# A change to a kernel

A Trainium2 kernel in Tile. Each change is traced through the code before it is run; then its result is given, and at the end why.

## The inputs

From the reference program:

~~~python
kernel_name = 'mk_conv_preact_d4_conv_nhwc192_a2f46e'
~~~

The reference program's inputs, by name, type and shape:

~~~text
x: float32 [8, 56, 56, 192]
L0_conv_p_w: float32 [576, 192]
L0_conv_p_b: float32 [576]
L0_conv_q_w: float32 [576, 192]
L0_conv_q_b: float32 [576]
L0_conv_v_w: float32 [576, 192]
L0_conv_v_b: float32 [576]
L0_conv_o_w: float32 [192, 576]
L0_conv_o_b: float32 [192]
L0_conv_slope: float32 [1, 576]
L0_conv_t1_w0: float32 [32, 1]
L0_conv_t1_b0: float32 [32]
L0_conv_t1_ws: float32 [3, 32, 32]
L0_conv_t1_bs: float32 [3, 32]
L0_conv_t1_wo: float32 [576, 32]
L0_conv_t1_bo: float32 [576]
L0_conv_t2_w0: float32 [32, 1]
L0_conv_t2_b0: float32 [32]
L0_conv_t2_ws: float32 [3, 32, 32]
L0_conv_t2_bs: float32 [3, 32]
L0_conv_t2_wo: float32 [576, 32]
L0_conv_t2_bo: float32 [576]
L1_conv_Wv: float32 [192, 192]
L1_conv_Wa: float32 [192, 486]
L1_conv_ba: float32 [486]
L1_conv_Wp: float32 [192, 192]
L1_conv_bp: float32 [192]
L2_conv_W_uv: float32 [192, 896]
L2_conv_b_uv: float32 [896]
L2_conv_gq_g: float32 [128]
L2_conv_gq_b: float32 [128]
L2_conv_gk_g: float32 [128]
L2_conv_gk_b: float32 [128]
L2_conv_lq_g: float32 [128]
L2_conv_lq_b: float32 [128]
L2_conv_lk_g: float32 [128]
L2_conv_lk_b: float32 [128]
L2_conv_rel_bias: float32 [225]
L2_conv_W_proj: float32 [384, 192]
L2_conv_b_proj: float32 [192]
L3_conv_A: float32 [192, 192]
L3_conv_Bv: float32 [192]
L3_conv_Cv: float32 [192]
L3_conv_Dv: float32 [192]
L3_conv_res_scale: float32 [1]
~~~

## The kernel

This version passes the check below. Parts that the changes do not touch are left out, as marked.

~~~python
from contextlib import ExitStack
import numpy as np
import concourse.bass as bass
import concourse.tile as tile
from concourse import mybir
F32 = mybir.dt.float32
AF = mybir.ActivationFunctionType
ALU = mybir.AluOpType
AX = mybir.AxisListType
PSUM = bass.MemoryType.PSUM
DRAM = bass.MemoryType.DRAM
C = 192
CP = 96
H = 56
HW = H * H
EPS = 1e-5
class Ctx:
    def __init__(self, tc):
        self.tc, self.nc, self.n = tc, tc.nc, 0
    def tile(self, pool, shape, tag, bufs=None):
        self.n += 1
        kw = {} if bufs is None else {"bufs": bufs}
        return pool.tile(list(shape), F32, tag=tag, name=f"{tag}_{self.n}", **kw)
def dma_queue(nc, i):
    return (nc.sync, nc.scalar)[i % 2]
class GroupNorm:
    def __init__(self, cx, es, gmat):
        self.cx = cx
        nc = cx.nc
        pool = es.enter_context(cx.tc.tile_pool(name="gn_c", bufs=1))
        self.g = cx.tile(pool, [CP, CP], "gmat")
        nc.sync.dma_start(self.g, gmat)
        self.eps = cx.tile(pool, [CP, 1], "eps")
        nc.vector.memset(self.eps, EPS)
        self.small = es.enter_context(cx.tc.tile_pool(name="gn_s", bufs=2))
    def __call__(self, xt, psum, tag="gn"):
        cx, nc = self.cx, self.cx.nc
        rstd = cx.tile(self.small, [CP, 2], "rstd")
        nbias = cx.tile(self.small, [CP, 2], "nbias")
        st = cx.tile(self.small, [CP, 2, 7, 6], "st")
        mv = cx.tile(self.small, [CP, 2, 2], "mv")
        for k in range(2):
            for j in range(7):
                nc.vector.bn_stats(st[:, k, j, :], xt[:, k, j * 448 : (j + 1) * 448])
            nc.vector.bn_aggr(mv[:, k, :], st[:, k, :, :].rearrange("p a b -> p (a b)"))
        mean = cx.tile(self.small, [CP, 2], "mean")
        nc.vector.tensor_copy(mean, mv[:, :, 0])
        gm = cx.tile(psum, [CP, 2], tag)
        nc.tensor.matmul(gm, self.g, mean, start=True, stop=True)
        gms = cx.tile(self.small, [CP, 2], "gms")
        nc.vector.tensor_copy(gms, gm)
        dev = cx.tile(self.small, [CP, 2], "dev")
        nc.vector.tensor_tensor(dev, mean, gms, ALU.subtract)
        nc.vector.tensor_tensor(dev, dev, dev, ALU.mult)
        nc.vector.tensor_tensor(dev, dev, mv[:, :, 1], ALU.add)
        gv = cx.tile(psum, [CP, 2], tag)
        nc.tensor.matmul(gv, self.g, dev, start=True, stop=True)
        sd = cx.tile(self.small, [CP, 2], "sd")
        nc.scalar.activation(sd, gv, AF.Sqrt, bias=self.eps)
        nc.vector.reciprocal(rstd, sd)
        nc.vector.scalar_tensor_tensor(nbias, gms, -1.0, rstd, ALU.mult, ALU.mult)
# ... lines 62 to 261 stand in the diff
    v[111] = 0.0
# ... lines 263 to 280 stand in the diff
            f"{t}_w0": i[f"{p}{t}_w0"].reshape(32, 1),
            f"{t}_b0": i[f"{p}{t}_b0"].reshape(32, 1),
# ... lines 283 to 289 stand in the diff
    return bass.AP(ap.tensor, ap.offset, [list(ap.ap[0]), *(list(d) for d in dims)])
def layer1(cx, xin, xout, w, consts):
    tc, nc = cx.tc, cx.nc
    B = len(xin)
    HD, KK, HEADS = 32, 9, 6
    N = 28
    NX = 14
    NG = 8
    NT, NR = 7, 4
    TW = NR * N
    NP = NX * KK
    W1 = H + 1
    HK = HEADS * KK
    scale = 0.25 * HD ** (-0.5)
    with ExitStack() as es:
        gn = GroupNorm(cx, es, consts["gmat"])
        cp = es.enter_context(tc.tile_pool(name="l1c", bufs=1))
        dp = es.enter_context(tc.tile_pool(name="l1d", bufs=3, space=DRAM))
        wv = cx.tile(cp, [CP, 2, C], "wv")
        nc.sync.dma_start(wv, w["Wv"].rearrange("(k p) c -> p k c", p=CP))
        wa = cx.tile(cp, [CP + 1, 2, KK * HK], "wa")
        nc.scalar.dma_start(wa[0:CP], w["Wa"].rearrange("(k p) c -> p k c", p=CP))
        nc.scalar.dma_start(wa[CP : CP + 1, 0], w["ba"])
        wp = cx.tile(cp, [CP, 2, C], "wp")
        nc.sync.dma_start(wp, w["Wp"].rearrange("(k p) c -> p k c", p=CP))
        bp = cx.tile(cp, [CP, 2], "bp")
        nc.scalar.dma_start(bp, w["bp"])
        xcs = [cx.tile(cp, [CP, 2, 2 * NR, N, KK], f"xc{i}") for i in range(2)]
        for xc in xcs:
            nc.vector.memset(xc[:, :, :, 0, :], 0.0)
        pools = [cx.tile(cp, [CP + 1, 2, 2 * NR, N], f"pool{i}") for i in range(2)]
        for pool4 in pools:
            nc.vector.memset(pool4[CP : CP + 1, 0], 4.0)
        bds = [cx.tile(cp, [NP, NG, NX, HK], f"bd{i}") for i in range(2)]
        for bd in bds:
            nc.gpsimd.memset(bd, 0.0)
        xp = es.enter_context(tc.tile_pool(name="l1x", bufs=2))
        wk = es.enter_context(tc.tile_pool(name="l1w", bufs=2))
        ps = es.enter_context(tc.tile_pool(name="l1p", bufs=2, space=PSUM))
        def load(b):
            xt = cx.tile(xp, [CP, 2, HW], "xt")
            for k in range(2):
                nc.sync.dma_start(xt[:, k], xin[b][:, k])
            return xt
        def patches(c):
            b, t0, nt, _ = chunks[c]
            xc, pool4 = xcs[c % 2], pools[c % 2]
            xt, (rstd, nbias) = xts[b], norms[b]
            y0, ny = NR * t0, NR * nt
            if t0 == 0:
                nc.gpsimd.memset(xc[:, :, 0, :, 0:3], 0.0)
            for k in range(2):
                s, o = rstd[:, k : k + 1], nbias[:, k : k + 1]
                v = xt[:, k].rearrange("p (y x) -> p y x", x=H)
                for q in range(KK):
                    i, j = divmod(q, 3)
# ... lines 346 to 348 left out
                    src = v[:, row : row + 2 * (ny - ry) - 1 : 2, x0 : x0 + 2 * (N - rx) - 1 : 2]
                    dst = xc[:, k, ry:ny, rx:, q]
                    if k == 0:
                        nc.scalar.activation(dst, src, AF.Identity, bias=o, scale=s)
                    else:
                        affine(nc.vector, dst, src, s, o)
                acc = pool4[0:CP, k, 0:ny]
                p = [xc[:, k, 0:ny, :, q] for q in (4, 5, 7, 8)]
                nc.gpsimd.tensor_tensor(acc, p[0], p[1], ALU.add)
                nc.gpsimd.tensor_tensor(acc, acc, p[2], ALU.add)
                nc.gpsimd.tensor_tensor(acc, acc, p[3], ALU.add)
        def attention(n):
            c, r0 = place[n]
            pool4 = pools[c % 2]
            pa = cx.tile(ps, [TW, HK, KK], "b")
            for k in range(2):
                nk = CP + 1 - k
                nc.tensor.matmul(
                    pa,
                    pool4[0:nk, k, r0 : r0 + NR, :],
                    wa[0:nk, k, :],
# ... lines 370 to 372 left out
            shape = [TW, HK, KK]
            top = cx.tile(wk, [TW, HK], "top")
            nc.vector.tensor_reduce(top, pa, AX.X, ALU.max)
            at = cx.tile(wk, shape, "at")
            nc.vector.tensor_tensor(at, pa, top.unsqueeze(2).to_broadcast(shape), ALU.subtract)
            nc.scalar.activation(at, at, AF.Exp, scale=scale)
            den = cx.tile(wk, [TW, HK], "den")
            nc.vector.tensor_reduce(den, at, AX.X, ALU.add)
            nc.vector.reciprocal(den, den)
            aq = cx.tile(wk, [TW, KK, HK], "aq")
            nc.vector.tensor_tensor(
                aq.rearrange("n q f -> n f q"), at, den.unsqueeze(2).to_broadcast(shape), ALU.mult
            )
            ad = cx.tile(dp, [TW, KK, HK], "ad")
            nc.sync.dma_start(ad, aq)
            return ad
        def spread(n, ad):
            bd = bds[n % 2]
            av = ad.rearrange("(g x) q f -> x q g f", x=NX)
            for x in range(NX):
                nc.sync.dma_start(bd[x * KK : (x + 1) * KK, :, x, :], av[x])
        def values(n):
            c, r0 = place[n]
            xc = xcs[c % 2]
            v = cx.tile(wk, [NP, NG, C], "v")
            for r in range(NR):
                pv = cx.tile(ps, [NP, 2, C], "v")
                for u in range(2):
                    for k in range(2):
                        nc.tensor.matmul(
                            pv[:, u, :],
                            xc[:, k, r0 + r, u * NX : (u + 1) * NX, :],
# ... lines 405 to 408 left out
                nc.scalar.copy(v[:, 2 * r : 2 * r + 2, :], pv)
            return v
        def attend(n, v, before):
            bd = bds[n % 2]
            now = [cx.tile(ps, [CP, 8, W1], f"y{c}") for c in range(2)]
            for g in range(NG):
                r, half = divmod(g, 2)
                x0 = N * half
                parts = []
                if r:
                    parts.append((now, 2 * r - 1, 0, 3))
                else:
                    parts.append((now, 0, 1, 2))
                    if before is not None:
                        parts.append((before, 7, 0, 1))
                for banks, row, i0, ni in parts:
                    for c in range(2):
                        for j0, nj in ((0, 2), (2, 1)):
                            for u in range(3):
                                h = 3 * c + u
                                rows = slice(u * HD, (u + 1) * HD)
                                nc.tensor.matmul(
                                    sub(banks[c][rows, row, x0 + j0 :], (2, NX), (W1, ni), (1, nj)),
                                    v[:, g, h * HD : (h + 1) * HD],
                                    sub(bd[:, g, 0, h * KK + 3 * i0 + j0 :], (HK, NX), (3, ni), (1, nj)),
                                    start=(g == 0 and banks is now and j0 == 0),
                                    stop=True,
                                    skip_group_check=True,
                                )
            return now
        def fold(xt, t, banks):
            ys = cx.tile(wk, [CP, 2, 8, H], "ys")
            for c in range(2):
                nc.scalar.copy(ys[:, c], banks[c][:, :, 1:])
            for m in range(2):
                pf = cx.tile(ps, [CP, 8 * H], "b")
                for k in range(2):
                    nc.tensor.matmul(
                        pf, wp[:, k, m * CP : (m + 1) * CP], ys[:, k], start=(k == 0), stop=(k == 1)
                    )
                xv = xt[:, m, t * 8 * H : (t + 1) * 8 * H]
                nc.vector.scalar_tensor_tensor(xv, pf, bp[:, m : m + 1], xv, ALU.add, ALU.add)
        def store(b, xt):
# ... lines 452 to 467 left out
        banks = None
        for n, (b, t) in enumerate(strips):
# ... lines 470 to 483 left out
            banks = now
# ... lines 485 to 497 left out
def layer2(cx, xin, xout, w, consts):
    tc, nc = cx.tc, cx.nc
    B = len(xin)
    E, S, WT = 384, 128, 64
    NCH = (HW + 127) // 128
    UNITS = [(4 * u, min(4, NCH - 4 * u)) for u in range((NCH + 3) // 4)]
    with ExitStack() as es:
        gn = GroupNorm(cx, es, consts["gmat"])
        cp = es.enter_context(tc.tile_pool(name="l2c", bufs=1))
        dp = es.enter_context(tc.tile_pool(name="l2d", bufs=1, space=DRAM))
# ... lines 508 to 510 left out
        def load(pool, b):
            xt = cx.tile(pool, [CP, 2, HW], "xt")
            for k in range(2):
                nc.sync.dma_start(xt[:, k], xin[b][:, k])
            return xt
        def normalize(b, xt, xw):
            for k in range(2):
                s, o = norms[:, b, 0, k : k + 1], norms[:, b, 1, k : k + 1]
                for r in range(7):
                    src = xt[:, k, r * 448 : (r + 1) * 448].rearrange("p (i v j) -> p v i j", i=8, j=8)
                    dst = xw[0:CP, k, r * 448 : (r + 1) * 448].rearrange("p (v i j) -> p v i j", i=8, j=8)
                    if r % 2:
                        nc.scalar.activation(dst, src, AF.Identity, bias=o, scale=s)
                    else:
                        affine(nc.vector, dst, src, s, o)
        with ExitStack() as ps1:
            c1 = ps1.enter_context(tc.tile_pool(name="l2c1", bufs=1))
            xp = ps1.enter_context(tc.tile_pool(name="l2x1", bufs=2))
            wk = ps1.enter_context(tc.tile_pool(name="l2w1", bufs=3))
            psa = ps1.enter_context(tc.tile_pool(name="l2a1", bufs=3, space=PSUM))
            psk = ps1.enter_context(tc.tile_pool(name="l2k1", bufs=1, space=PSUM))
# ... lines 532 to 602 left out
        c2 = es.enter_context(tc.tile_pool(name="l2c2", bufs=1))
        psb = es.enter_context(tc.tile_pool(name="l2b", bufs=8, space=PSUM))
# ... lines 605 to 614 left out
        bias = cx.tile(c2, [128, WT], "bias")
# ... lines 616 to 624 left out
        tables = []
        with tc.tile_pool(name="l2t", bufs=1) as tp:
# ... lines 627 to 643 left out
        xp = es.enter_context(tc.tile_pool(name="l2x", bufs=2))
        wp = es.enter_context(tc.tile_pool(name="l2xw", bufs=1))
        wk = es.enter_context(tc.tile_pool(name="l2w", bufs=2))
        n_unit = 0
        xt = load(xp, 0)
# ... lines 649 to 777 left out
def layer3(cx, xin, xout, w, consts):
    tc, nc = cx.tc, cx.nc
    B = len(xin)
    G = 2 if B % 2 == 0 else 1
    NS = G * H + G
    with ExitStack() as es:
        gn = GroupNorm(cx, es, consts["gmat"])
        cp = es.enter_context(tc.tile_pool(name="l3c", bufs=1))
# ... lines 786 to 793 left out
        bv, cv = vec[:, 0, :], vec[:, 1, :]
        xp = es.enter_context(tc.tile_pool(name="l3x", bufs=2))
        hp = es.enter_context(tc.tile_pool(name="l3h", bufs=1))
        wk = es.enter_context(tc.tile_pool(name="l3w", bufs=2))
        psc = es.enter_context(tc.tile_pool(name="l3p", bufs=3, space=PSUM))
        psg = es.enter_context(tc.tile_pool(name="l3g", bufs=2, space=PSUM))
        def load(g):
            xt = cx.tile(xp, [CP, 2, G, HW], "xt")
            for i in range(G):
                for k in range(2):
                    nc.sync.dma_start(xt[:, k, i], xin[g * G + i][:, k])
            return xt
# ... lines 806 to 829 left out
        def step(h, t):
            ps = cx.tile(psc, [CP, 2, NS], "h")
            for m in range(2):
                for k in range(2):
                    nc.tensor.matmul(
                        ps[:, m, :],
                        am[:, k, m * CP : (m + 1) * CP],
                        h[:, k, t - 1, :],
                        start=(k == 0),
                        stop=(k == 1),
                    )
            nc.vector.tensor_tensor(h[:, :, t, :], ps, h[:, :, t, :], ALU.add)
# ... lines 842 to 857 left out
        xt = load(0)
        for g in range(B // G):
            nxt = load(g + 1) if g + 1 < B // G else None
            hh = cx.tile(hp, [CP, 2, H, NS], "hh")
# ... lines 862 to 877 left out
    cx = Ctx(tc)
    B = d["x"].shape[0]
    with ExitStack() as es:
        dp = es.enter_context(tc.tile_pool(name="mid", bufs=1, space=DRAM))
# ... lines 882 to 884 left out
        ims.append([out[b] for b in range(B)])
# ... lines 886 to 892 left out
    B = x.shape[0]
# ... lines 894 to 915 left out
~~~

## The check

Each version is built for the chip and then run in the instruction-level simulator with its race detector on. The run must end, and the outputs must be finite and agree with the reference within bounds. A version can fail by a data race, a semaphore race, a deadlock, NaN or inf, wrong values, a read of memory that it has not written, or a refusal by the build. The simulator fills memory that was never written with NaN and refuses most reads of bytes that still belong to an earlier tile. Tile gives a tile its slot at its first write; tiles of one tag take their slots in the order in which the code first writes them, while other ready work may be reordered; a deadlock over slots is found when the kernel is built.

## Change 1, to the kernel above

~~~diff
--- before.py
+++ after.py
@@ -62,200 +62,469 @@
         return rstd, nbias
 def affine(eng, out, in_, scale, bias):
     eng.tensor_scalar(out, in_, scale, bias, ALU.mult, ALU.add)
+CA, CB = 128, 64
+HH, HQ = H // 2, HW // 2
+def image_dma(queue, dram, xa, xb, store=False):
+    parts = [(xa[0:CP], dram[:, 0]), (xa[CP:CA], dram[0 : CA - CP, 1])]
+    for h in range(2):
+        parts.append((xb[h * CB : (h + 1) * CB], dram[CA - CP :, 1, h * HQ : (h + 1) * HQ]))
+    for s, d in parts:
+        if store:
+            queue.dma_start(d, s)
+        else:
+            queue.dma_start(s, d)
+def sub(ap, *dims):
+    return bass.AP(ap.tensor, ap.offset, [list(ap.ap[0]), *(list(d) for d in dims)])
+class GroupNormSplit:
+    def __init__(self, cx, es, gmat):
+        self.cx = cx
+        nc = cx.nc
+        pool = es.enter_context(cx.tc.tile_pool(name="gs_c", bufs=1))
+        self.g = cx.tile(pool, [128, 2, 2, 128], "gmat")
+        nc.sync.dma_start(self.g, gmat)
+        self.eps = cx.tile(pool, [128, 1], "eps")
+        nc.vector.memset(self.eps, EPS)
+        self.small = es.enter_context(cx.tc.tile_pool(name="gs_s", bufs=2))
+    def spread(self, psum, tag, v):
+        nc = self.cx.nc
+        ps = self.cx.tile(psum, [128, 2], tag)
+        for m in range(2):
+            for k in range(2):
+                nc.tensor.matmul(
+                    ps[:, m : m + 1], self.g[:, k, m, :], v[:, k : k + 1], start=(k == 0), stop=(k == 1)
+                )
+        return ps
+    def __call__(self, xa, xb, psum, tag):
+        cx, nc = self.cx, self.cx.nc
+        mv = cx.tile(self.small, [128, 2, 2], "mv")
+        for k, (x, n) in enumerate(((xa, 7), (xb, 4))):
+            st = cx.tile(self.small, [128, n, 6], f"st{k}")
+            w = x.shape[-1] // n
+            for j in range(n):
+                nc.vector.bn_stats(st[:, j, :], x[:, j * w : (j + 1) * w])
+            nc.vector.bn_aggr(mv[:, k, :], st.rearrange("p a b -> p (a b)"))
+        mean = cx.tile(self.small, [128, 2], "mean")
+        nc.vector.tensor_copy(mean, mv[:, :, 0])
+        gms = cx.tile(self.small, [128, 2], "gms")
+        nc.vector.tensor_copy(gms, self.spread(psum, tag, mean))
+        dev = cx.tile(self.small, [128, 2], "dev")
+        nc.vector.tensor_tensor(dev, mean, gms, ALU.subtract)
+        nc.vector.tensor_tensor(dev, dev, dev, ALU.mult)
+        nc.vector.tensor_tensor(dev, dev, mv[:, :, 1], ALU.add)
+        sd = cx.tile(self.small, [128, 2], "sd")
+        nc.scalar.activation(sd, self.spread(psum, tag, dev), AF.Sqrt, bias=self.eps)
+        rstd = cx.tile(self.small, [128, 2], "rstd")
+        nc.vector.reciprocal(rstd, sd)
+        nbias = cx.tile(self.small, [128, 2], "nbias")
+        nc.vector.scalar_tensor_tensor(nbias, gms, -1.0, rstd, ALU.mult, ALU.mult)
+        return rstd, nbias
 def layer0(cx, xin, xout, w, consts):
     tc, nc = cx.tc, cx.nc
     B = len(xin)
-    D1, NDC = 576, 6
+    NS, DS = 9, 64
+    NC = 5
     NP = 112
+    T2, T1 = slice(0, H), slice(64, 64 + H)
     with ExitStack() as es:
-        gn = GroupNorm(cx, es, consts["gmat"])
+        gn = GroupNormSplit(cx, es, w["gmat"])
         cp = es.enter_context(tc.tile_pool(name="l0c", bufs=1))
         dp = es.enter_context(tc.tile_pool(name="l0d", bufs=1, space=DRAM))
-        ident = cx.tile(cp, [H, H], "ident")
-        nc.sync.dma_start(ident, consts["ident"][0:H, 0:H])
-        toep = []
+        np_ = es.enter_context(tc.tile_pool(name="l0n", bufs=2))
+        tp = es.enter_context(tc.tile_pool(name="l0t", bufs=2))
+        wk = es.enter_context(tc.tile_pool(name="l0w", bufs=2))
+        ps1 = es.enter_context(tc.tile_pool(name="l0a", bufs=4, space=PSUM))
+        ps2 = es.enter_context(tc.tile_pool(name="l0b", bufs=2, space=PSUM))
+        def load_raw(b):
+            xa, xb = cx.tile(np_, [CA, HW], "xa"), cx.tile(np_, [128, HQ], "xb")
+            image_dma(nc.sync, xin[b], xa, xb)
+            return xa, xb
+        first = load_raw(0)
+        ident = cx.tile(cp, [128, 128], "ident")
+        nc.sync.dma_start(ident, consts["ident"])
+        wqv = [cx.tile(cp, [128, 9, 128], f"wqv{k}") for k in range(2)]
+        wp = [cx.tile(cp, [128, NC, 128], f"wp{k}") for k in range(2)]
+        for k in range(2):
+            nc.scalar.dma_start(wqv[k], w[f"w_qv{k}"])
+        bqv = cx.tile(cp, [128, 9], "bqv")
+        nc.scalar.dma_start(bqv, w["b_qv"])
+        eds = []
         with ExitStack() as pes:
             pp = pes.enter_context(tc.tile_pool(name="l0p", bufs=1))
-            pps = pes.enter_context(tc.tile_pool(name="l0pp", bufs=2, space=PSUM))
             rpe = cx.tile(pp, [32, NP], "rpe")
             nc.sync.dma_start(rpe, consts["rpe"])
-            sl = cx.tile(pp, [CP, NDC], "sl")
+            sl = cx.tile(pp, [DS, NS], "sl")
             nc.sync.dma_start(sl, w["slope"])
             nc.vector.tensor_scalar(sl, sl, 0.0, 1.0, ALU.max, ALU.min)
             nc.vector.tensor_scalar(sl, sl, 1.0 - 0.95, 0.95, ALU.mult, ALU.add)
-            decay = cx.tile(pp, [CP, NDC, NP], "decay")
+            decay = cx.tile(pp, [DS, NP, NS], "decay")
             nc.vector.memset(decay, 1.0)
-            nc.vector.tensor_copy(decay[:, :, 56], sl)
-            nc.vector.tensor_copy(decay[:, :, 54], sl)
+            nc.vector.tensor_copy(decay[:, 56, :], sl)
+            nc.vector.tensor_copy(decay[:, 54, :], sl)
             n = 1
             while n < 55:
                 m = min(n, 55 - n)
-                for dc in range(NDC):
-                    by = decay[:, dc, 55 + n : 56 + n]
-                    nc.vector.tensor_scalar(
-                        decay[:, dc, 56 + n : 56 + n + m], decay[:, dc, 56 : 56 + m], by, None, ALU.mult
-                    )
-                    nc.vector.tensor_scalar(
-                        decay[:, dc, 55 - n - m : 55 - n], decay[:, dc, 55 - m : 55], by, None, ALU.mult
-                    )
+                by = decay[:, 55 + n : 56 + n, :].to_broadcast([DS, m, NS])
+                nc.vector.tensor_tensor(
+                    decay[:, 56 + n : 56 + n + m, :], decay[:, 56 : 56 + m, :], by, ALU.mult
+                )
+                nc.vector.tensor_tensor(
+                    decay[:, 55 - n - m : 55 - n, :], decay[:, 55 - m : 55, :], by, ALU.mult
+                )
                 n += m
             for t in (1, 2):
-                w0 = cx.tile(pp, [32, 1], f"w0{t}")
-                b0 = cx.tile(pp, [32, 1], f"b0{t}")
-                ws = cx.tile(pp, [32, 3, 32], f"ws{t}")
-                bs = cx.tile(pp, [32, 3], f"bs{t}")
-                wo = cx.tile(pp, [32, D1], f"wo{t}")
-                bo = cx.tile(pp, [CP, NDC], f"bo{t}")
+                w0 = cx.tile(pp, [32, 1], "mw0")
+                b0 = cx.tile(pp, [32, 1], "mb0")
+                ws = cx.tile(pp, [32, 3, 32], "mws")
+                bs = cx.tile(pp, [32, 3], "mbs")
+                wo = cx.tile(pp, [32, NS * DS], "mwo")
+                bo = cx.tile(pp, [DS, NS], "mbo")
                 for i, (dst, name) in enumerate(
                     ((w0, "w0"), (b0, "b0"), (ws, "ws"), (bs, "bs"), (wo, "wo"), (bo, "bo"))
                 ):
                     dma_queue(nc, i).dma_start(dst, w[f"t{t}_{name}"])
-                hh = cx.tile(pp, [32, NP], f"h{t}", bufs=2)
+                hh = cx.tile(pp, [32, NP], "mh", bufs=2)
                 affine(nc.vector, hh, rpe, w0, b0)
                 nc.vector.tensor_scalar(hh, hh, 0.0, None, ALU.max)
                 for i in range(3):
-                    ps = cx.tile(pps, [32, NP], "mlp")
+                    ps = cx.tile(ps1, [32, NP], "b")
                     nc.tensor.matmul(ps, ws[:, i, :], hh, start=True, stop=True)
-                    hh = cx.tile(pp, [32, NP], f"h{t}", bufs=2)
+                    hh = cx.tile(pp, [32, NP], "mh", bufs=2)
                     nc.vector.tensor_scalar(hh, ps, bs[:, i : i + 1], 0.0, ALU.add, ALU.max)
-                e = cx.tile(pp, [CP, NDC, NP], f"e{t}")
-                for dc in range(NDC):
-                    ps = cx.tile(pps, [CP, NP], "mlpo")
-                    nc.tensor.matmul(ps, wo[:, dc * CP : (dc + 1) * CP], hh, start=True, stop=True)
+                e = cx.tile(pp, [DS, NS, NP], f"e{t}")
+                for s in range(NS):
+                    ps = cx.tile(ps1, [DS, NP], "b")
+                    nc.tensor.matmul(ps, wo[:, s * DS : (s + 1) * DS], hh, start=True, stop=True)
                     nc.vector.scalar_tensor_tensor(
-                        e[:, dc, :], ps, bo[:, dc : dc + 1], decay[:, dc, :], ALU.add, ALU.mult
+                        e[:, s, :], ps, bo[:, s : s + 1], decay[:, :, s], ALU.add, ALU.mult
                     )
-                ed = cx.tile(dp, [CP, NDC, NP], f"ed{t}")
-                nc.sync.dma_start(ed, e)
-                tx = cx.tile(dp, [H, NDC, CP, H], f"tx{t}")
-                for j in range(H):
-                    dma_queue(nc, j).dma_start(
-                        tx[j], ed[:, :, 55 - j : 111 - j].rearrange("p k i -> k p i")
+                ed = cx.tile(dp, [NS * DS + 1, NP], f"ed{t}")
+                nc.sync.dma_start(ed[0 : NS * DS].rearrange("(s d) o -> d s o", d=DS), e)
+                nc.sync.dma_start(ed[NS * DS :], e[0:1, 0, :])
+                eds.append(ed)
+        xp = es.enter_context(tc.tile_pool(name="l0x", bufs=1))
+        tables = [cx.tile(dp, [2, H, DS, H], f"tt{s}") for s in range(NS)]
+        for k in range(2):
+            nc.scalar.dma_start(wp[k], w[f"w_p{k}"])
+        bp = cx.tile(cp, [128, NC], "bp")
+        nc.scalar.dma_start(bp, w["b_p"])
+        wo = cx.tile(cp, [128, NC, C], "wo")
+        nc.scalar.dma_start(wo, w["w_o"])
+        bo = cx.tile(cp, [128, 2], "bo")
+        nc.scalar.dma_start(bo, w["b_o"])
+        qv = cx.tile(cp, [128, H, 120], "qv")
+        nc.vector.memset(qv[:, :, H:64], 0.0)
+        qq = cx.tile(cp, [120, DS, H], "qq")
+        for _ in range(4):
+            z = cx.tile(ps1, [128, 512], "b")
+            nc.vector.memset(z, 0.0)
+        def normalize(xa, xb):
+            rstd, nbias = gn(xa, xb, ps1, "b")
+            for k, x in enumerate((xa, xb)):
+                affine(nc.vector, x, x, rstd[:, k : k + 1], nbias[:, k : k + 1])
+        def toeplitz(b, s):
+            tt = cx.tile(tp, [120, DS, H], "tt")
+            if b:
+                for r, rows in enumerate((T2, T1)):
+                    nc.sync.dma_start(tt[rows], tables[s][r])
+                return tt
+            n = DS // 4
+            for u in range(4):
+                st = cx.tile(wk, [120, n, NP], "st", bufs=1)
+                for r, rows in enumerate((T2, T1)):
+                    ed = eds[1 - r]
+                    at = ed.offset + (s * DS + u * n) * NP
+                    src = bass.AP(ed.tensor, at, [[1, H], [1, n * NP]])
+                    nc.sync.dma_start(st[rows].rearrange("p d o -> p (d o)"), src)
+                    nc.gpsimd.tensor_copy(tt[rows, u * n : (u + 1) * n, :], st[rows, :, 0:H])
+            for r, rows in enumerate((T2, T1)):
+                nc.sync.dma_start(tables[s][r], tt[rows])
+            return tt
+        def project(xn, c, g):
+            n = 7 * H
+            sqv = []
+            tail = c == NC - 1
+            def gates(m):
+                j = 2 * c + m
+                ps = cx.tile(ps2, [128, 2, 512], "c")
+                for h in range(2):
+                    at = h * HQ + g * n
+                    nc.tensor.matmul(
+                        ps[:, h, 0:n], wqv[0][:, j, :], xn[0][:, at : at + n], start=True, stop=False
                     )
-                toep.append(tx)
-        wqv = cx.tile(cp, [CP + 1, 2, NDC, C], "wqv")
-        nc.sync.dma_start(wqv[0:CP], w["w_qv"].rearrange("(k p) c d -> p k c d", p=CP))
-        nc.scalar.dma_start(wqv[CP : CP + 1, 0], w["b_qv"])
-        wp = cx.tile(cp, [CP, 2, D1], "wp")
-        nc.sync.dma_start(wp, w["w_p"].rearrange("(k p) d -> p k d", p=CP))
-        bp = cx.tile(cp, [CP, NDC], "bp")
-        nc.scalar.dma_start(bp, w["b_p"])
-        wo = cx.tile(cp, [CP, NDC, C], "wo")
-        nc.scalar.dma_start(wo, w["w_o"].rearrange("(k p) c -> p k c", p=CP))
-        bo = cx.tile(cp, [CP, 2], "bo")
-        nc.scalar.dma_start(bo, w["b_o"])
-        xs = cx.tile(cp, [CP + 1, 2, H, 120], "xs")
-        nc.vector.memset(xs[:, :, :, H:64], 0.0)
-        nc.vector.memset(xs[CP : CP + 1, 0, :, 0:H], 1.0)
-        nc.vector.memset(xs[CP : CP + 1, 0, :, 64:120], 1.0)
-        lt = cx.tile(cp, [120, CP, H], "lt")
-        rt = cx.tile(cp, [120, CP, H], "rt")
-        nc.gpsimd.memset(lt[32:64], 0.0)
-        nc.gpsimd.memset(rt[32:64], 0.0)
-        ot = cx.tile(cp, [H, H, CP], "ot")
-        xp = es.enter_context(tc.tile_pool(name="l0x", bufs=2))
-        wk = es.enter_context(tc.tile_pool(name="l0w", bufs=2))
-        psa = es.enter_context(tc.tile_pool(name="l0a", bufs=2, space=PSUM))
-        psb = es.enter_context(tc.tile_pool(name="l0b", bufs=4, space=PSUM))
-        def load(b):
-            xt = cx.tile(xp, [CP, 2, HW], "xt")
+                for h in range(2):
+                    rows = slice(h * CB, (h + 1) * CB)
+                    nc.tensor.matmul(
+                        ps[:, h, 0:n], wqv[1][rows, j, :], xn[1][rows, g * n : (g + 1) * n],
+                        start=False, stop=True,
+                    )
+                if tail:
+                    for i, name in enumerate("qv"):
+                        t = cx.tile(wk, [128, 2, n], f"s{name}")
+                        rows = slice(i * DS, (i + 1) * DS)
+                        nc.scalar.activation(
+                            t[0:DS], ps[rows, :, 0:n], AF.Silu, bias=bqv[rows, j : j + 1]
+                        )
+                        sqv.append(t[0:DS])
+                else:
+                    t = cx.tile(wk, [128, 2, n], "sq" if m == 0 else "sv")
+                    nc.scalar.activation(t, ps[:, :, 0:n], AF.Silu, bias=bqv[:, j : j + 1])
+                    sqv.append(t)
+                if len(sqv) == 2:
+                    multiply()
+            def multiply():
+                rows = slice(0, DS if tail else 128)
+                nc.vector.tensor_tensor(
+                    sub(qv[rows, 7 * g :, 64 + H - 1 :], (HH * 120, 2), (120, 7), (-1, H)),
+                    *(t.rearrange("p u (h w) -> p u h w", w=H) for t in sqv), ALU.mult,
+                )
+                for u in range(2):
+                    eng = nc.vector if g == 3 and u else nc.gpsimd
+                    eng.tensor_tensor(
+                        sub(qv[rows, :, H - 1 - 7 * g - HH * u :], (120, H), (-1, 7)),
+                        *(t[:, u].rearrange("p (h w) -> p w h", w=H) for t in sqv), ALU.mult,
+                    )
+            return [lambda m=m: gates(m) for m in range(1 if tail else 2)]
+        def turn(s, k, ps=None):
+            e = s % 2 * DS
+            ps = cx.tile(ps1, [120, DS, 8], "b") if ps is None else ps
+            for i in range(8):
+                nc.tensor.transpose(
+                    ps[:, :, i], qv[e : e + DS, 8 * k + i, :], ident[e : e + DS, e : e + DS]
+                )
+            return lambda: keep(k, ps)
+        def keep(k, ps):
+            dst = qq[:, :, 8 * k : 8 * k + 8]
+            if k % 2:
+                nc.scalar.copy(dst, ps)
+            else:
+                nc.vector.tensor_copy(dst, ps)
+        def ahead(s):
+            ps = cx.tile(ps2, [128, 2, 512], "c")
             for k in range(2):
-                nc.sync.dma_start(xt[:, k], xin[b][:, k])
-            return xt
-        def normalize(xt):
-            rstd, nbias = gn(xt, psb, "b")
-            for k in range(2):
-                v = xt[:, k].rearrange("p (h w) -> p h w", w=H)
-                s, o = rstd[:, k : k + 1], nbias[:, k : k + 1]
-                affine(nc.vector, xs[0:CP, k, :, 64:120], v, s, o)
-                nc.scalar.activation(
-                    xs[0:CP, k, :, 0:H].rearrange("p w h -> p h w"), v, AF.Identity, bias=o, scale=s
+                kept.append(turn(s, k, ps[0:120, k].rearrange("p (d i) -> p d i", i=8)))
+        def convolve(s, tt, ot, between):
+            tail = s == NS - 1
+            for r in range(2 if tail else 1):
+                banks = [cx.tile(ps1, [128, 8, H], "b") for _ in range(4)]
+                def product(rows, k, v, u, first):
+                    d = (r * 32 if tail else u * 32) + 8 * k + v
+                    a, b = (qq, tt) if rows is T2 else (tt, qq)
+                    nc.tensor.matmul(
+                        banks[k][u * 64 : u * 64 + H, v, :], a[rows, d, :], b[rows, d, :],
+                        start=(first and v == 0), stop=True, skip_group_check=True,
+                    )
+                for i, (k2, k1) in enumerate(((0, 2), (1, 3), (2, 0), (3, 1))):
+                    if i == 2:
+                        for f in between[r]:
+                            f()
+                    for v in range(8):
+                        for u in range(1 if tail else 2):
+                            product(T2, k2, v, u, i < 2)
+                            product(T1, k1, v, u, i < 2)
+                for k in (2, 0, 3, 1):
+                    if tail:
+                        dst = ot[0:H, :, r * 32 + 8 * k : r * 32 + 8 * k + 8]
+                        src = banks[k][0:H].rearrange("p d h -> p h d")
+                    else:
+                        d0 = s % 4 * 32 + 8 * k
+                        dst, src = ot[:, d0 : d0 + 8, :], banks[k][0:120]
+                    if k % 2:
+                        nc.scalar.copy(dst, src)
+                    else:
+                        nc.vector.tensor_copy(dst, src)
+        def add(m, j, x, ps):
+            if j == 0:
+                nc.vector.scalar_tensor_tensor(x, ps, bo[:, m : m + 1], x, ALU.add, ALU.add)
+            else:
+                nc.vector.tensor_tensor(x, ps, x, ALU.add)
+        def post(j, xn, ot, acc):
+            n = 4 * H
+            def gate(g):
+                pss = [cx.tile(ps2, [128, 2, 512], "c") for _ in range(2)]
+                for u in range(2):
+                    for h in range(2):
+                        at = h * HQ + g * n
+                        nc.tensor.matmul(
+                            pss[u][:, h, 0:n], wp[0][:, 2 * j + u, :], xn[0][:, at : at + n],
+                            start=True, stop=False,
+                        )
+                for u in range(2):
+                    for h in range(2):
+                        rows = slice(h * CB, (h + 1) * CB)
+                        nc.tensor.matmul(
+                            pss[u][:, h, 0:n], wp[1][rows, 2 * j + u, :],
+                            xn[1][rows, g * n : (g + 1) * n], start=False, stop=True,
+                        )
+                sps = []
+                for u in range(2):
+                    sp = cx.tile(wk, [128, 2, n], f"sp{u}")
+                    nc.scalar.activation(
+                        sp, pss[u][:, :, 0:n], AF.Silu, bias=bp[:, 2 * j + u : 2 * j + u + 1]
+                    )
+                    sps.append(sp)
+                pt = cx.tile(ps2, [128, 2, 512], "c")
+                for h in range(2):
+                    for i in range(4):
+                        nc.tensor.transpose(
+                            pt[:, h, i * 120 : (i + 1) * 120],
+                            ot[:, :, h * HH + 4 * g + i],
+                            ident[0:120, 0:120],
+                        )
+                pos = []
+                for u in range(2):
+                    po = cx.tile(wk, [128, 2, 4, H], f"po{u}")
+                    src = pt[:, :, 0:480].rearrange("p h (i c) -> p h i c", c=120)
+                    nc.vector.tensor_tensor(
+                        po, sps[u].rearrange("p h (i c) -> p h i c", c=H),
+                        src[:, :, :, u * 64 : u * 64 + H], ALU.mult,
+                    )
+                    pos.append(po.rearrange("p h i c -> p h (i c)"))
+                return pos
+            def out(g, pos):
+                pa = cx.tile(ps1, [128, 2, n], "b")
+                for u in range(2):
+                    nc.tensor.matmul(
+                        pa, wo[:, 2 * j + u, 0:CA], pos[u], start=(u == 0), stop=(u == 1)
+                    )
+                pb = cx.tile(ps1, [128, n], "b")
+                for u in range(2):
+                    for h in range(2):
+                        nc.tensor.matmul(
+                            pb[h * CB : (h + 1) * CB], wo[:, 2 * j + u, CA:], pos[u][:, h, :],
+                            start=(u == 0), stop=(u == 1), skip_group_check=True,
+                        )
+                xv = acc[0].rearrange("p (h c) -> p h c", h=2)[:, :, g * n : (g + 1) * n]
+                add(0, j, xv, pa)
+                add(1, j, acc[1][:, g * n : (g + 1) * n], pb)
+            state = {}
+            def step(g):
+                state[g] = gate(g)
+                if g:
+                    out(g - 1, state.pop(g - 1))
+                if g == 6:
+                    out(g, state.pop(g))
+            return [lambda g=g: step(g) for g in range(7)]
+        def post_tail(xn, ot, acc):
+            n = 7 * H
+            sides = [slice(p * DS, (p + 1) * DS) for p in range(2)]
+            def rows(x, r0, p):
+                return x.rearrange("p (i two w) -> p i two w", two=2, w=H)[:, r0 : r0 + 7, p, :]
+            def step(g):
+                ps = cx.tile(ps2, [128, 2, 512], "c")
+                for h in range(2):
+                    for p in range(2):
+                        nc.tensor.matmul(
+                            ps[sides[p], h, 0:n], wp[0][:, NC - 1, 0:DS],
+                            rows(xn[0], h * 14 + g * 7, p),
+                            start=True, stop=False, skip_group_check=True,
+                        )
+                for p in range(2):
+                    for h in range(2):
+                        nc.tensor.matmul(
+                            ps[sides[p], h, 0:n], wp[1][sides[h], NC - 1, 0:DS],
+                            rows(xn[1][sides[h]], g * 7, p),
+                            start=False, stop=True, skip_group_check=True,
+                        )
+                sp = cx.tile(wk, [128, 2, n], "sq")
+                nc.scalar.activation(sp, ps[:, :, 0:n], AF.Silu, bias=bp[:, NC - 1 : NC])
+                pt = cx.tile(ps2, [128, 2, 512], "c")
+                for h in range(2):
+                    for i in range(7):
+                        r = h * HH + g * 14 + 2 * i
+                        nc.tensor.transpose(
+                            pt[:, h, i * H : (i + 1) * H],
+                            ot[0:H, r : r + 2, :].rearrange("p i d -> p (i d)"),
+                            ident[0:H, 0:H],
+                        )
+                po = cx.tile(wk, [128, 2, n], "sv")
+                nc.vector.tensor_tensor(po, sp, pt[:, :, 0:n], ALU.mult)
+                for h in range(2):
+                    pas = [cx.tile(ps1, [128, n], "b") for _ in range(2)]
+                    for p in range(2):
+                        nc.tensor.matmul(
+                            pas[p], wo[sides[p], NC - 1, 0:CA], po[sides[p], h, :], start=True, stop=True
+                        )
+                    for p in range(2):
+                        add(0, NC - 1, rows(acc[0], h * 14 + g * 7, p), pas[p].rearrange("p (i w) -> p i w", w=H))
+                pbs = [cx.tile(ps1, [128, n], "b") for _ in range(2)]
+                for h in range(2):
+                    for p in range(2):
+                        nc.tensor.matmul(
+                            pbs[p][sides[h]], wo[sides[p], NC - 1, CA:], po[sides[p], h, :],
+                            start=True, stop=True, skip_group_check=True,
+                        )
+                for p in range(2):
+                    add(1, NC - 1, rows(acc[1], g * 7, p), pbs[p].rearrange("p (i w) -> p i w", w=H))
+            return [lambda g=g: step(g) for g in range(2)]
+        def merge(a, b):
+            n = max(len(a), len(b))
+            for i in range(n):
+                for x in (a, b):
+                    for f in x[i * len(x) // n : (i + 1) * len(x) // n]:
+                        f()
+        def new_acc(b):
+            acc = cx.tile(xp, [CA, HW], "acca"), cx.tile(xp, [128, HQ], "accb")
+            image_dma(nc.sync, xin[b], *acc)
+            return acc
+        xn = first
+        normalize(*xn)
+        tt = toeplitz(0, 0)
+        for g in range(4):
+            merge(project(xn, 0, g), [])
+        fill, after, nxt, kept = [], None, None, []
+        for b in range(B):
+            acc = None
+            for s in range(NS):
+                even, end = s % 2 == 0, s == NS - 1
+                last = b == B - 1
+                for f in kept:
+                    f()
+                hold = 2 if end and last else 0
+                merge(
+                    [lambda k=k: turn(s, k)() for k in range(len(kept), 7)], fill[: len(fill) - hold]
                 )
-        def load_toeplitz(dc):
-            nc.sync.dma_start(lt[0:H], toep[1][:, dc])
-            nc.sync.dma_start(rt[64:120], toep[0][:, dc])
-        def qv(dc, g):
-            ps = cx.tile(psa, [120, 2, 512], "qv")
-            for u in range(4):
-                i = 4 * g + u
-                for k in range(2):
-                    nk = CP + 1 - k
-                    nc.tensor.matmul(
-                        ps[:, u // 2, (u % 2) * C : (u % 2 + 1) * C],
-                        xs[0:nk, k, i, :],
-                        wqv[0:nk, k, dc, :],
-                        start=(k == 0),
-                        stop=(k == 1),
-                    )
-            sq = cx.tile(wk, [120, 2, 2, 2, CP], "sq")
-            nc.scalar.activation(
-                sq.rearrange("p a b c d -> p a (b c d)"), ps[:, :, 0 : 2 * C], AF.Silu
-            )
-            sv = sq.rearrange("p a b c d -> p (a b) c d")
-            for eng, dst, r in ((nc.vector, rt, 0), (nc.gpsimd, lt, 64)):
-                eng.tensor_tensor(
-                    dst[r : r + H, :, 4 * g : 4 * g + 4].rearrange("p d i -> p i d"),
-                    sv[r : r + H, :, 0, :],
-                    sv[r : r + H, :, 1, :],
-                    ALU.mult,
-                )
-        def convolve():
-            for g in range(12):
-                ps = cx.tile(psb, [H, 8, H], "b")
-                for u in range(8):
-                    d = 8 * g + u
-                    nc.tensor.matmul(ps[:, u, :], lt[:, d, :], rt[:, d, :], start=True, stop=True)
-                dst = ot[:, :, 8 * g : 8 * g + 8].rearrange("p w d -> p d w")
-                if g % 3 == 2:
-                    nc.scalar.copy(dst, ps)
+                fill, kept = fill[len(fill) - hold :], []
+                if after is not None:
+                    image_dma(nc.sync, xout[b - 1], *after, store=True)
+                    after = None
+                if s == 0:
+                    acc = new_acc(b)
+                    if not last:
+                        nxt = load_raw(b + 1)
+                if s == 5 and not last:
+                    normalize(*nxt)
+                if not (end and last):
+                    t_next = toeplitz(b + end, (s + 1) % NS)
+                if s % 4 == 0:
+                    ot = cx.tile(cp, [H, H, DS] if end else [120, 128, H], "ot")
+                if end and last:
+                    between = [fill[0:1], fill[1:2]]
+                elif even and not end:
+                    between = [[lambda: ahead(s + 1)]]
                 else:
-                    nc.vector.tensor_copy(dst, ps)
-        def post(xt, dc, g):
-            pt = cx.tile(psb, [CP, 8, H], "b")
-            for u in range(8):
-                nc.tensor.transpose(pt[:, u, :], ot[:, 8 * g + u, :], ident)
-            pp = cx.tile(psb, [CP, 8, H], "b")
-            for k in range(2):
-                nc.tensor.matmul(
-                    pp,
-                    wp[:, k, dc * CP : (dc + 1) * CP],
-                    xs[0:CP, k, 8 * g : 8 * g + 8, 0:H],
-                    start=(k == 0),
-                    stop=(k == 1),
-                )
-            sp = cx.tile(wk, [CP, 8, H], "sp")
-            nc.scalar.activation(sp, pp, AF.Silu, bias=bp[:, dc : dc + 1])
-            po = cx.tile(wk, [CP, 8, H], "po")
-            nc.vector.tensor_tensor(po, sp, pt, ALU.mult)
-            for m in range(2):
-                py = cx.tile(psb, [CP, 8, H], "b")
-                nc.tensor.matmul(py, wo[:, dc, m * CP : (m + 1) * CP], po, start=True, stop=True)
-                xv = xt[:, m].rearrange("p (h w) -> p w h", w=H)[:, 8 * g : 8 * g + 8, :]
-                if dc == 0:
-                    nc.vector.scalar_tensor_tensor(xv, py, bo[:, m : m + 1], xv, ALU.add, ALU.add)
-                else:
-                    nc.vector.tensor_tensor(xv, py, xv, ALU.add)
-        xt = load(0)
-        for b in range(B):
-            normalize(xt)
-            nxt = load(b + 1) if b + 1 < B else None
-            for dc in range(NDC):
-                load_toeplitz(dc)
-                for g in range(14):
-                    qv(dc, g)
-                    if dc and g % 2:
-                        post(xt, dc - 1, g // 2)
-                convolve()
-            for g in range(7):
-                post(xt, NDC - 1, g)
-            for k in range(2):
-                nc.scalar.dma_start(xout[b][:, k], xt[:, k])
-            xt = nxt
+                    c = 0 if end else s // 2 + 1
+                    steps = [f for g in range(4) for f in project(nxt if end else xn, c, g)]
+                    n = 2 if end else 1
+                    merge(steps[:-n], [])
+                    between = [[f] for f in steps[-n:]]
+                convolve(s, tt, ot, between)
+                fill = post(s // 4, xn, ot, acc) if s in (3, 7) else []
+                tt = t_next
+            fill, after = post_tail(xn, ot, acc), acc
+            xn = nxt
+        merge(fill, [])
+        image_dma(nc.sync, xout[B - 1], *after, store=True)
 def gn_matrix():
     g = np.zeros((CP, CP), np.float32)
     for i in range(0, CP, 6):
         g[i : i + 6, i : i + 6] = 1.0 / 6.0
     return g
+def gn_matrix_split():
+    group = np.arange(C) // 6
+    of = np.stack([group[:CA], np.tile(group[CA:], 2)])
+    g = (of[:, :, None, None] == of[None, None]).astype(np.float32)
+    g *= np.array([1 / 6, 1 / 12], np.float32)[:, None, None, None]
+    return g.transpose(1, 0, 2, 3)
 def rpe_row():
     k = np.arange(112)
     v = np.where(k < 55, -(k + 1.0), k - 55.0)
@@ -263,18 +532,37 @@
     return np.broadcast_to(v.astype(np.float32), (32, 112)).copy()
 def lay_l0(i):
     p = "L0_conv_"
+    q, v = i[p + "q_w"].T, i[p + "v_w"].T
+    cols = []
+    for c in range(4):
+        cols += [(q, range(128 * c, 128 * c + 128)), (v, range(128 * c, 128 * c + 128))]
+    qv = np.stack(
+        [a[:, list(r)] for a, r in cols] + [np.concatenate([q[:, 512:], v[:, 512:]], axis=1)], axis=1
+    )
+    bq, bv = i[p + "q_b"], i[p + "v_b"]
+    bqv = np.stack(
+        [(bq if n % 2 == 0 else bv)[list(r)] for n, (_, r) in enumerate(cols)]
+        + [np.concatenate([bq[512:], bv[512:]])],
+        axis=1,
+    )
+    sub, d = np.divmod(np.arange(128), 32)
+    order = [256 * j + 64 * sub + 32 * u + d for j in range(2) for u in range(2)]
+    order.append(512 + np.arange(128) % 64)
+    pw, ow = i[p + "p_w"].T, i[p + "o_w"].T
+    wp = np.stack([pw[:, o] for o in order], axis=1)
+    twice = lambda a: np.concatenate([a[CA:], a[CA:]])
+    bo = i[p + "o_b"]
     out = {
-        "w_qv": np.concatenate(
-            [i[p + "q_w"].T.reshape(C, 6, CP), i[p + "v_w"].T.reshape(C, 6, CP)], axis=2
-        ),
-        "b_qv": np.concatenate(
-            [i[p + "q_b"].reshape(1, 6, CP), i[p + "v_b"].reshape(1, 6, CP)], axis=2
-        ),
-        "w_p": i[p + "p_w"].T,
-        "b_p": i[p + "p_b"].reshape(6, CP).T,
-        "w_o": i[p + "o_w"].T,
-        "b_o": i[p + "o_b"].reshape(2, CP).T,
-        "slope": i[p + "slope"].reshape(6, CP).T,
+        "w_qv0": qv[:CA],
+        "w_qv1": twice(qv),
+        "b_qv": bqv,
+        "w_p0": wp[:CA],
+        "w_p1": twice(wp),
+        "b_p": np.stack([i[p + "p_b"][o] for o in order], axis=1),
+        "w_o": np.stack([ow[o] for o in order], axis=1),
+        "b_o": np.stack([bo[:CA], np.tile(bo[CA:], 2)], axis=1),
+        "slope": i[p + "slope"].reshape(9, 64).T,
+        "gmat": gn_matrix_split(),
     }
     for t in ("t1", "t2"):
         out |= {
@@ -283,7 +571,7 @@
             f"{t}_ws": i[f"{p}{t}_ws"].transpose(2, 0, 1),
             f"{t}_bs": i[f"{p}{t}_bs"].T,
             f"{t}_wo": i[f"{p}{t}_wo"].T,
-            f"{t}_bo": i[f"{p}{t}_bo"].reshape(6, CP).T,
+            f"{t}_bo": i[f"{p}{t}_bo"].reshape(9, 64).T,
         }
     return {n: np.ascontiguousarray(a) for n, a in out.items()}
 def sub(ap, *dims):
~~~

### Trace

1. The diff, in order.
 - New helpers `image_dma` and `sub`. `GroupNormSplit` has pools gs_c and gs_s and a [128,2,2,128] matrix.
 - `layer0` is rewritten. PSUM pools are l0a (tag "b", 4 bufs) and l0b (tag "c", 2 bufs). SBUF tags include xa/xb, qv, qq, tt, st, ot, sq/sv, sp, po and acca/accb. DRAM tiles are ed{t} and tt{s}.
 - `toeplitz` reads a skewed DRAM view. `turn` steps are interleaved with `post` and `post_tail` steps through `merge`; `ahead` and the last `project` steps run inside `convolve`, from `between`.
 - Host packing changes in `gn_matrix_split` and `lay_l0`.

2. Image split. `xa[0:96]` takes `dram[:, 0]` and `xa[96:128]` takes `dram[0:32, 1]`. `xb` takes 64 channels for each half of 1568 pixels. Everything is covered.

3. Norm. Chunks are 3136/7 = 448 and 1568/4 = 392. The matrix weights are 1/6 for k=0 and 1/12 for k=1, and each duplicated channel counts twice at 1/12. In `spread`, m=1's start clears the bank's bits after column 0 has finished. The Trainium skill's PSUM page says that the bits are cleared, not the data, so column 0 survives.

4. Toeplitz skew. `[[1, H], [1, n * NP]]` gives st[j,d,o] = ed[at + j + 112d + o], so tt[j,d,i] = ed[d][i+j], with a largest index of 110. The old form was ed[55-j+i], and reversed writes into qv supply j' = 55-j. The last read starts at (512+48)*112 = 62720 and ends at offset 62720+55+1791 = 64566. ed holds 577*112 = 64624 elements, and row 576 is written by `ed[NS * DS :]`. In bounds.

5. qv writes. The T1 side starts at column 119 and goes down to 64. The T2 side starts at 55-7g-28u; for g=3, u=1 it is 6, ending at 0. Columns 56:64 come from `memset(qv[:, :, H:64], 0.0)`, so each transpose of 120 columns reads written bytes.

6. SBUF sum per partition, padded.
 - gs: 2048+32+1024 = 3104.
 - l0c: 512+9216+5120+64+32+3840+32+26880+14336+28672 = 88704.
 - l0n: 2*(12544+6272) = 37632.
 - l0t: 28672.
 - l0w: 7168 + 4*3136 + 8*1792 = 34048.
 - l0x: 18816.
 The total is 210976 against about 212,800, so about 1,800 bytes remain. The setup pool closes before l0x opens and is about 17 KiB, smaller than l0x. PSUM is 4 + 2*2 = 8 banks, exactly all.

7. Accumulation in `convolve`. i=0 touches banks 0 and 2, i=1 banks 1 and 3, i=2 banks 2 and 0, i=3 banks 3 and 1. Only `first and v == 0` starts. u=0 covers quadrants 0-1 and u=1 quadrants 2-3, so neither clears the other's bits. Row tiles 0 and 64 write different banks within each i. The sums hold.

8. `ahead(s + 1)` is run for s = 0, 2, 4, 6. It holds one "c" tile until `for f in kept: f()` at the next s, with no other "c" write between, and the remaining turns start at k=2. Closed.

9. Can the held steps of the last image lock up? At s=8 the new ot is first written by the r=0 copies, while `between[1]` still has step 6 reading the old ot, and tag ot has one slot. The copies need the transposes of gate(6). Those need only "c" tiles: pss6 follows pt5, and pt5 is freed by po5, whose slot came free when out(3) ran. No "b" slot is needed. out(4) does wait for a "b" slot, but its work can be passed over while the products of i=2,3, already in owned banks, run. A schedule exists because ready work may be reordered. This depends on that reordering; no closed cycle appears.

10. Who writes every byte the bank copies read? For s < 8 the outputs are `banks[k][u * 64 : u * 64 + H, v, :]`, so rows 0:56 for u=0 and rows 64:120 for u=1. The evacuation is `dst, src = ot[:, d0 : d0 + 8, :], banks[k][0:120]`, which includes rows 56:64. At s=0, bank 0 is written in rows 0..55 and 64..119 by T2 and later by T1, and rows 56..63 by neither. The skill's PSUM page says a matmul sets bits on a quadrant's inactive partitions but leaves their data untouched, so the matmul does not fill them.

11. Does another line fill them? The code has four tiles `z = cx.tile(ps1, [128, 512], "b")` with `nc.vector.memset(z, 0.0)`. They put finite values into the physical slots before the loop, if the four take distinct slots. But each z is its own tile, released after its memset. `banks` are later tiles of tag "b", and nothing writes rows 56:64 under them. By then the rows hold bytes of z or of a later "b" tile such as the norm's [128,2] `ps`, a `turn` tile (120 rows, written in full), or `pa`. The values are finite, so NaN would not be the symptom, and in `post` the columns 56:64 of each transposed group are dropped by `u * 64 : u * 64 + H`. Numerically harmless, yet the read is of bytes that still belong to an earlier tile, which the check refuses. It occurs on every schedule, likely at the first copy, k=2 at s=0.

12. Remaining places. The tail copies read `banks[k][0:H]`, all written. `ps[:, :, 0:n]`, `pt[:, :, 0:480]` and `pt[:, :, 0:n]` are written in full. tt rows 56:64 are never read, because matmuls use T2 or T1, and the table stores do too. In `post`, ot has rows 0:120, supplied only by the copies of step 10. Host order 256j+64sub+32u+d agrees with ot column s%4*32+8k+v and row half u.

13. Weighing. The indices, accumulation groups and space close, the space narrowly. Step 9 depends on scheduling and shows no cycle. Step 11 is met first and on every schedule: rows 56..63 of each convolution bank for s < 8 are read without a write under that tile. The z memsets show the gap was known, and they would suffice if only never-written memory were refused, which keeps a pass possible. The forecast is a refused read of another tile's bytes.

Verdict before the run: it reads memory that it has not written, or goes out of bounds (chance of passing: 40 in 100).

### Result

The version read memory that it had not written, or went out of bounds.

~~~text
RuntimeError: Attempt to read data for psum tensor b_153_539 (id: 46) accessed memory that's potentially conflicting with
  - b_139_463 (line 23, 
~~~

## Trying a fix

Steps 10 and 11 found this. Counting tiles, `b_139` lies fourteen before `b_153`: the `turn` tile of k=3 at s=0 and `banks[0]`, four "b" tiles on; by the message the two share a slot. Line 23 is likely the allocation in `Ctx.tile`; the message is cut there.

~~~diff
--- before.py
+++ after.py
@@ -307,4 +307,7 @@
             for r in range(2 if tail else 1):
                 banks = [cx.tile(ps1, [128, 8, H], "b") for _ in range(4)]
+                if not tail:
+                    for bank in banks:
+                        nc.vector.memset(bank[32:64], 0.0)
                 def product(rows, k, v, u, first):
                     d = (r * 32 if tail else u * 32) + 8 * k + v
~~~

Each bank now owns rows 56:64: the memset writes 32:64 and the products overwrite 32:56 after their starting matmul clears the bits. The 120-row copies then give `ot` defined rows for the transposes. No space is added, and all four banks were already claimed before `between[r]` runs. The tail, with the held steps of step 9, keeps its order. A wrong value or race hidden behind the first copy remains the main risk. Chance of passing: 83 in 100.

The patched version failed with a data race.

~~~text
PsumBankConflict: PSUM bank conflict (core 0): PE WRITE(b_153_539) and the earlier PE WRITE(b_153_539) both use PSUM bank 3, partitions 0-31, and nothing orders them: the earlier instruction is PE instruction #153 and engine PE is only synchronized with PE instructions through #120. PSUM collision: two Tensor Engine matmuls from different row tiles (stationary operands at SBUF partitions 0 and 64, tiling mode 64x64) write the same PSUM bank quadrant (partitions 0-55 and 0-55) without ordering. The PE array runs different row tiles of one tiling mode concurrently; on trn2 this is NRT error 1004 (PSUM_COLLISION) at 4 or more fp32 columns per matmul and silently wrong sums at 1-2 columns. Order the two with a semaphore wait, or put them on different banks. (neuron-cc's scheduler fences such pairs, in a pass concourse does not run; Tile serializes the accesses to each PSUM bank.)
[cut]
~~~

### A second try, on top of the first

The first fault is gone, and a second one now shows. Both writes are to `b_153`, which is `banks[0]`. At i=0 `product` sends T2 to bank 0, from stationary rows 0:56; at i=2 it sends T1 there, from rows 64:120. Both cover partitions 0-55. PE is synchronized with itself only through #120, while #153 is the earlier write. Step 7 compared the row tiles only within each i, but banks 1, 2 and 3 change row tile in the same way. Tile leaves two TensorE accesses to one bank in queue order. A repair must supply a wait between the halves. Another engine's read of each bank gives it, without four more banks. The other printed mixes keep one 64-row tile per bank: `turn`, `gates`, `post`, `pas`, `pbs`.

~~~diff
--- before.py
+++ after.py
@@ -215,4 +215,5 @@
         nc.vector.memset(qv[:, :, H:64], 0.0)
         qq = cx.tile(cp, [120, DS, H], "qq")
+        mark = cx.tile(cp, [120, 8], "mark")
         for _ in range(4):
             z = cx.tile(ps1, [128, 512], "b")
@@ -319,4 +320,7 @@
                 for i, (k2, k1) in enumerate(((0, 2), (1, 3), (2, 0), (3, 1))):
                     if i == 2:
+                        m = H if tail else 120
+                        for bank in banks:
+                            nc.vector.tensor_copy(mark[0:m], bank[0:m, :, 0])
                         for f in between[r]:
                             f()
~~~

Each copy reads one column of all eight products of its bank, so it follows every first-half write there. The second-half products must wait for that read, which orders the two row tiles through VectorE. All rows read are written: 120 with the memset, 56 in the tail. `mark` takes 32 of the about 1,800 spare bytes. The new waits could tighten step 9's schedule, and an ordering fault elsewhere may still be hidden. Chance of passing: 76 in 100.

The patched version passed the check.

The run confirms that both faults the messages named are gone; nothing was run on a chip. The first patch was run alone and failed with the race; the second was not run alone. The memset gives the check a write under the tile for rows whose values `post` drops, while the `mark` copies supply an order that the row tiles lacked. It gives up the overlap of the two halves of `convolve` and adds VectorE work. "all eight products" is false for s < 8: a bank has sixteen, eight `v` times two `u`. Naming `banks[0]` and k=3 rests on a tile count that is not printed in full. "A repair must supply a wait" is too strict: the message also allows different banks. By the printed code the z loop could now go, but that was not run.

## Why change 1 failed

In this check most reads, the bank copies among them, must be covered by writes under the tile that is read. That rule comes from the message and the stated check. Before the change, `convolve` wrote all 56 rows of its `ps` and copied all of them, from stationary operands of 120 rows, so it had neither a hole nor two row tiles.

The second rule: the Trainium skill's PSUM page says that different row tiles may not write one bank at the same time, and Tile gives two TensorE writes queue order only. Two row tiles of one tiling mode that write the same bank quadrant need a wait or an explicit drain between them, or different banks; another engine's access to the bank between the two writes, as in the patch, is one way to get the wait.

On a chip the stale rows are finite, the z memsets and the later "b" tiles having filled the slots with finite values, and the PSUM page says a matmul leaves inactive partitions' data untouched. `post` drops columns 56:64, so likely only the checker objects (not run). The row-tile fault is different: the second message gives error 1004 for it on trn2.

The trace in hindsight. The first fault was reached in steps 10 and 11. The second was missed: step 7 is right that the row tiles use different banks within each i, but its "The sums hold" does not follow, because at i=2 and i=3 each bank gets the other row tile. Step 13 repeats this when it says that the accumulation groups close.

One number is wrong. Step 6 says the setup pool is "about 17 KiB"; padded, it comes to 16352 bytes, about 16 KiB, still below l0x's 18816. The main total, 210976, recounts correctly.

The first result settles that finite leftovers are refused as another tile's bytes. Step 11's "k=2 at s=0" is right about s=0 but not about k=2, since by the tile count `b_153_539` is `banks[0]`. Step 9's lock-up did not occur: the build produced a program each time, and the patched version ran to the end.

To carry over. When a tile is written in separate partition blocks and evacuated by one wide slice, list the partitions each write covers under that very tile; a memset of an earlier tile in the same slot does not fill the gap for this check. List too, over the tile's whole life, which row tile of the PE array writes each 32-partition quadrant of a bank; where it changes within one tiling mode, look for a wait or an explicit drain between the two.
